# Graph convolution, graph attention, linear attention mixer and top-two expert feed-forward

A Trainium2 kernel in Tile, and a series of changes to it. Each change is traced through the code, then its result is given.

The kernel first sorts edges by destination block with VectorE and TensorE, scatters packed edges into eight DRAM `slots` tiles, and computes normalised node rows on VectorE and, with TensorE, the linear attention mix. Two edge passes then gather rows from `ytab` and `gtab` by indirect DMA, form one-hot matrices on VectorE, and add TensorE products into `acc` at a register-selected block. The feed-forward stage chooses two experts for each node, scatters the normalised rows into the DRAM tile `xs` at distinct slots, and loads 256 rows per trip as `xg` for two matmul layers with Gelu between them. Results go to `ys` and are gathered back into `xres`. Tile derives the semaphores from tracked accesses; the scatters into `xs` are declared free of dependencies within group "put", and manual dependencies also tie each `xg` load to them.

## The inputs

The reference program's inputs, by name, type and shape:

~~~text
x: float32 [6250, 256]
src: int32 [100000]
dst: int32 [100000]
L0_gnn_W1: float32 [256, 256]
L0_gnn_b1: float32 [256]
L0_gnn_W2: float32 [256, 256]
L0_gnn_att_src: float32 [256]
L0_gnn_att_dst: float32 [256]
L0_gnn_b2: float32 [256]
L0_mix_w_qkv: float32 [1536, 256]
L0_mix_w_out: float32 [256, 512]
L0_mix_b_out: float32 [256]
L0_ffn_Wg: float32 [256, 8]
L0_ffn_bg: float32 [8]
L0_ffn_W1: float32 [8, 256, 512]
L0_ffn_b1: float32 [8, 512]
L0_ffn_W2: float32 [8, 512, 256]
L0_ffn_b2: float32 [8, 256]
~~~

## The kernel

This version passes the check below.

~~~python
from contextlib import ExitStack
import concourse.bass as bass
import concourse.tile as tile
from concourse import mybir
from concourse._compat import with_exitstack
from concourse.masks import make_identity
FP = mybir.dt.float32
BF = mybir.dt.bfloat16
I32 = mybir.dt.int32
U16 = mybir.dt.uint16
AF = mybir.ActivationFunctionType
ALU = mybir.AluOpType
AX = mybir.AxisListType
PSUM = bass.MemoryType.PSUM
DVE = mybir.EngineType.DVE
ACT = mybir.EngineType.Activation
SP = mybir.EngineType.SP
P = 128
BIG = 1.0e30
def row_broadcast(ap, n):
    return bass.AP(tensor=ap.tensor, offset=ap.offset, ap=[[0, P], [1, n]])
@with_exitstack
def graph_block(
    ctx: ExitStack,
    tc: tile.TileContext,
    x: bass.AP,
    src: bass.AP,
    dst: bass.AP,
    gnn_W1: bass.AP,
    gnn_b1: bass.AP,
    gnn_W2: bass.AP,
    att_src: bass.AP,
    att_dst: bass.AP,
    gnn_b2: bass.AP,
    w_qkv: bass.AP,
    w_out: bass.AP,
    b_out: bass.AP,
    Wg: bass.AP,
    bg: bass.AP,
    f_W1: bass.AP,
    f_b1: bass.AP,
    f_W2: bass.AP,
    f_b2: bass.AP,
    out: bass.AP,
):
    nc = tc.nc
    N, D = x.shape
    E = src.shape[0]
    NX, _, H = f_W1.shape
    HEADS, DH = 8, 64
    INNER = HEADS * DH
    EPS = 1e-5
    NB = (N + P - 1) // P
    FULL = N // P
    LAST = N - FULL * P
    EP = 125
    EC = E // EP
    assert EP * EC == E and D == 2 * P and INNER == 4 * P and H == 4 * P
    G = 8
    NT = -(-((E + NB * (P - 1)) // P) // G) * G
    NGRP = NT // G
    NS = 8
    HT = NT // 2
    assert HT <= 512 and NB <= P
    PAIR = 2 * P
    NPAIR = (2 * N + NX * (PAIR - 1)) // PAIR
    NSLOT = NPAIR * PAIR
    def rows(i):
        return P if i < FULL else LAST
    const = ctx.enter_context(tc.tile_pool(name="const", bufs=1))
    keep = ctx.enter_context(tc.tile_pool(name="keep", bufs=1))
    dram = ctx.enter_context(tc.tile_pool(name="dram", bufs=1, space=bass.MemoryType.DRAM))
    ident = const.tile([P, P], FP, name="ident")
    make_identity(nc, ident)
    iota_f = const.tile([P, P], FP, name="iota_f")
    nc.gpsimd.iota(iota_f, pattern=[[1, P]], base=0, channel_multiplier=0, allow_small_or_imprecise_dtypes=True)
    iota_v = const.tile([P, P], FP, name="iota_v")
    nc.gpsimd.iota(iota_v, pattern=[[1, P]], base=P, channel_multiplier=0, allow_small_or_imprecise_dtypes=True)
    pcol = const.tile([P, 1], FP, name="pcol")
    nc.gpsimd.iota(pcol, pattern=[[0, 1]], base=0, channel_multiplier=1, allow_small_or_imprecise_dtypes=True)
    ones = const.tile([P, P], FP, name="ones")
    nc.vector.memset(ones, 1.0)
    eps_t = const.tile([P, 1], FP, name="eps_t")
    nc.vector.memset(eps_t, EPS)
    b1_bc = const.tile([P, D], FP, name="b1_bc")
    nc.scalar.dma_start(b1_bc, row_broadcast(gnn_b1, D))
    b2_bc = const.tile([P, D], FP, name="b2_bc")
    nc.scalar.dma_start(b2_bc, row_broadcast(gnn_b2, D))
    xres = keep.tile([P, NB, D], FP, name="xres")
    RW = D + 2
    dinv = keep.tile([P, NB], FP, name="dinv")
    srcidx = keep.tile([P, NT], I32, name="srcidx")
    dlx = keep.tile([P, NT], FP, name="dlx")
    pen = keep.tile([P, NT], FP, name="pen")
    blk_i = keep.tile([1, NT], I32, name="blk_i")
    OHT = keep.tile([NB, NT], FP, name="OHT")
    w2x = keep.tile([P, 2, D + 2], FP, name="w2x")
    ytab = dram.tile([N, D], FP, name="ytab")
    gtab = dram.tile([N, RW], FP, name="gtab")
    xs = dram.tile([NSLOT, D], FP, name="xs")
    slots = [dram.tile([P * NT, 1], I32, name=f"slots{k}") for k in range(NS)]
    with ExitStack() as s1:
        edge = s1.enter_context(tc.tile_pool(name="edge", bufs=1))
        e2 = s1.enter_context(tc.tile_pool(name="e2", bufs=2))
        dense = s1.enter_context(tc.tile_pool(name="dense", bufs=1))
        d2 = s1.enter_context(tc.tile_pool(name="d2", bufs=2))
        ps1 = s1.enter_context(tc.tile_pool(name="ps1", bufs=1, space=PSUM))
        dst_i = edge.tile([EP, EC], I32, name="dst_i")
        nc.sync.dma_start(dst_i, dst.rearrange("(p c) -> p c", c=EC))
        src_i = edge.tile([EP, EC], I32, name="src_i")
        nc.sync.dma_start(src_i, src.rearrange("(p c) -> p c", c=EC))
        XL = 12
        for i in range(0, FULL, XL):
            nc.sync.dma_start(
                xres[:, i : i + XL, :], x[i * P : (i + XL) * P, :].rearrange("(i p) d -> p i d", p=P)
            )
        nc.sync.dma_start(xres[:LAST, FULL, :], x[FULL * P :, :])
        nothing = dense.tile([P, 4 * D], FP, name="nothing")
        nc.gpsimd.memset(nothing, 0.0)
        nc.sync.dma_start(
            xs.rearrange("(p a r) d -> p a (r d)", p=P, r=4),
            nothing[:, None, :].to_broadcast([P, NSLOT // (4 * P), 4 * D]),
        )
        w1 = dense.tile([P, 2, D], FP, name="w1")
        nc.scalar.dma_start(w1, gnn_W1.rearrange("(k p) d -> p k d", p=P))
        nc.scalar.dma_start(w2x[:, :, 0:D], gnn_W2.rearrange("(k p) d -> p k d", p=P))
        att = dense.tile([P, 2, 2], FP, name="att")
        nc.scalar.dma_start(att[:, :, 0:1], att_src.rearrange("(k p x) -> p k x", p=P, x=1))
        nc.scalar.dma_start(att[:, :, 1:2], att_dst.rearrange("(k p x) -> p k x", p=P, x=1))
        wq = dense.tile([P, 4, D], FP, name="wq")
        nc.scalar.dma_start(wq, w_qkv[0:INNER, :].rearrange("(j p) c -> p j c", p=P))
        wo = dense.tile([P, 2, INNER], FP, name="wo")
        nc.scalar.dma_start(wo, w_out.rearrange("(o p) c -> p o c", p=P))
        bo = dense.tile([1, D], FP, name="bo")
        nc.scalar.dma_start(bo, b_out.rearrange("(x d) -> x d", x=1))
        merged = edge.tile([P, NT], I32, name="merged")
        nc.gpsimd.memset(merged, 0)
        for k in range(NS):
            nc.scalar.dma_start(slots[k].rearrange("(p t) x -> p (t x)", p=P), merged)
        blk_f = edge.tile([EP, EC], FP, name="blk_f")
        dl_i = edge.tile([EP, EC], I32, name="dl_i")
        dl_f = edge.tile([EP, EC], FP, name="dl_f")
        nc.vector.tensor_single_scalar(dl_i, dst_i, P - 1, op=ALU.bitwise_and)
        nc.vector.tensor_copy(dl_f, dl_i)
        nc.vector.tensor_single_scalar(dst_i, dst_i, 7, op=ALU.logical_shift_right)
        nc.vector.tensor_copy(blk_f, dst_i)
        pk = src_i
        nc.vector.tensor_scalar(pk, src_i, 8, P, op0=ALU.logical_shift_left, op1=ALU.bitwise_or)
        nc.vector.tensor_tensor(pk, pk, dl_i, op=ALU.bitwise_or)
        onesE = edge.tile([EP, EC], FP, name="onesE")
        nc.gpsimd.memset(onesE, 1.0)
        pos = edge.tile([EP, EC], FP, name="pos")
        nc.vector.memset(pos, 0.0)
        cnt = edge.tile([EP, NB], FP, name="cnt")
        for b in range(NB):
            oh = e2.tile([EP, EC], BF, name="oh")
            nc.vector.tensor_scalar(oh, blk_f, float(b), None, op0=ALU.is_equal)
            run = e2.tile([EP, EC], FP, name="run")
            nc.vector.tensor_tensor_scan(run, onesE, oh, 0.0, op0=ALU.mult, op1=ALU.add)
            nc.vector.copy_predicated(pos, oh.bitcast(U16), run)
            nc.scalar.copy(cnt[:, b : b + 1], run[:, EC - 1 : EC])
        upper = edge.tile([EP, EP], FP, name="upper")
        nc.vector.tensor_scalar(upper, iota_f[:EP, :EP], pcol[:EP], None, op0=ALU.is_gt)
        before = ps1.tile([EP, NB], FP, name="small")
        nc.tensor.matmul(before, upper, cnt, start=True, stop=True)
        base = edge.tile([EP, NB], FP, name="base")
        nc.vector.tensor_copy(base, before)
        total = ps1.tile([P, NB], FP, name="small")
        nc.tensor.matmul(total, ones[:EP, :], cnt, start=True, stop=True)
        nt_i = edge.tile([P, NB], I32, name="nt_i")
        nc.vector.tensor_scalar(nt_i, total, float(P - 1), None, op0=ALU.add)
        nc.vector.tensor_single_scalar(nt_i, nt_i, 7, op=ALU.logical_shift_right)
        bounds = edge.tile([P, 2, NB], FP, name="bounds")
        nt_f = edge.tile([P, NB], FP, name="nt_f")
        nc.vector.tensor_copy(nt_f, nt_i)
        nc.vector.tensor_tensor_scan(bounds[:, 1, :], ones[:, :NB], nt_f, 0.0, op0=ALU.mult, op1=ALU.add)
        nc.vector.tensor_sub(bounds[:, 0, :], bounds[:, 1, :], nt_f)
        nc.vector.scalar_tensor_tensor(
            base, bounds[:EP, 0, :], float(P), base, op0=ALU.mult, op1=ALU.add
        )
        nc.vector.tensor_scalar(base, base, -1.0, None, op0=ALU.add)
        for b in range(NB):
            oh = e2.tile([EP, EC], BF, name="oh")
            nc.vector.tensor_scalar(oh, blk_f, float(b), None, op0=ALU.is_equal)
            nc.vector.scalar_tensor_tensor(pos, oh, base[:, b : b + 1], pos, op0=ALU.mult, op1=ALU.add)
        pos_i = dst_i
        addr = edge.tile([EP, EC], I32, name="addr")
        nc.vector.tensor_copy(pos_i, pos)
        nc.vector.tensor_single_scalar(dl_i, pos_i, P - 1, op=ALU.bitwise_and)
        nc.vector.tensor_single_scalar(pos_i, pos_i, 7, op=ALU.logical_shift_right)
        nc.vector.scalar_tensor_tensor(addr, dl_i, float(NT), pos_i, op0=ALU.mult, op1=ALU.add)
        for c in range(EC):
            nc.gpsimd.indirect_dma_start(
                out=slots[c % NS][:, :],
                out_offset=bass.IndirectOffsetOnAxis(ap=addr[:, c : c + 1], axis=0),
                in_=pk[:, c : c + 1],
                in_offset=None,
            )
        nc.vector.memset(bounds[:, 1, NB - 1 : NB], 1.0e9)
        bcol = edge.tile([NB, 2], FP, name="bcol")
        for j in range(2):
            pt = ps1.tile([P, P], FP, name="small")
            nc.tensor.transpose(pt[:NB, :], bounds[:, j, :], ident)
            nc.vector.tensor_copy(bcol[:, j : j + 1], pt[:NB, 0:1])
        blk_t = edge.tile([P, NT], FP, name="blk_t")
        iota_t = blk_t[:NB, :]
        nc.gpsimd.iota(iota_t, pattern=[[1, NT]], base=0, channel_multiplier=0, allow_small_or_imprecise_dtypes=True)
        nc.vector.tensor_scalar(OHT, iota_t, bcol[:, 0:1], None, op0=ALU.is_ge)
        nc.vector.scalar_tensor_tensor(OHT, iota_t, bcol[:, 1:2], OHT, op0=ALU.is_lt, op1=ALU.mult)
        bval = edge.tile([NB, P], FP, name="bval")
        nc.vector.tensor_scalar(bval, ones[:NB, :], pcol[:NB], None, op0=ALU.mult)
        for h in range(2):
            pb = ps1.tile([P, HT], FP, name="small")
            nc.tensor.matmul(pb, bval, OHT[:, h * HT : (h + 1) * HT], start=True, stop=True)
            nc.vector.tensor_copy(blk_t[:, h * HT : (h + 1) * HT], pb)
        nc.vector.tensor_copy(blk_i, blk_t[0:1, :])
        nc.vector.memset(pen[:, 0:1], -BIG)
        nc.vector.tensor_tensor(pen[:, 1:], blk_t[:, 1:], blk_t[:, : NT - 1], op=ALU.not_equal)
        nc.vector.tensor_scalar(pen[:, 1:], pen[:, 1:], -BIG, None, op0=ALU.mult)
        iota_b = edge.tile([P, P], BF, name="iota_b")
        nc.vector.tensor_copy(iota_b, iota_f)
        deg = ps1.tile([P, NB], FP, name="deg")
        KD = 8
        for c0 in range(0, EC, KD):
            ohd = e2.tile([EP, KD, P], BF, name="ohd")
            ohb = e2.tile([EP, KD, NB], BF, name="ohb")
            nc.vector.tensor_tensor(
                ohb, iota_f[:EP, None, :NB].to_broadcast([EP, KD, NB]),
                blk_f[:, c0 : c0 + KD, None].to_broadcast([EP, KD, NB]), op=ALU.is_equal,
            )
            for k in range(KD):
                c = c0 + k
                nc.vector.tensor_scalar(ohd[:, k, :], iota_b[:EP], dl_f[:, c : c + 1], None, op0=ALU.is_equal)
                nc.tensor.matmul(deg, ohd[:, k, :], ohb[:, k, :], start=(c == 0), stop=(c == EC - 1))
        sdeg = edge.tile([P, NB], FP, name="sdeg")
        nc.scalar.activation(sdeg, deg, AF.Sqrt, bias=ones[:, 0:1], scale=1.0)
        nc.vector.reciprocal(dinv, sdeg)
        mv = dense.tile([P, NB, 2], FP, name="mv")
        nc.vector.memset(mv[:, NB - 1, :], 1.0)
        rstd = dense.tile([P, NB], FP, name="rstd")
        for i in range(NB):
            n = rows(i)
            st = d2.tile([P, 6], FP, name="st")
            nc.vector.bn_stats(st[:n], xres[:n, i, :])
            nc.vector.bn_aggr(mv[:n, i, :], st[:n])
        nc.scalar.activation(rstd, mv[:, :, 1], AF.Sqrt, bias=eps_t, scale=1.0)
        nc.vector.reciprocal(rstd, rstd)
        wkvT = dense.tile([P, 2, 2 * INNER], FP, name="wkvT")
        for j in range(8):
            wr = d2.tile([P, D], FP, name="wr")
            nc.scalar.dma_start(wr, w_qkv[INNER + j * P : INNER + (j + 1) * P, :])
            pt = ps1.tile([P, 2, P], FP, name="tp", bufs=2)
            for k in range(2):
                nc.tensor.transpose(pt[:, k, :], wr[:, k * P : (k + 1) * P], ident)
            nc.scalar.copy(wkvT[:, :, j * P : (j + 1) * P], pt)
        wmean = dense.tile([P, 2, 2 * HEADS], FP, name="wmean")
        for k in range(2):
            wk3 = wkvT[:, k, :].rearrange("p (h d) -> p h d", d=DH)
            nc.vector.tensor_reduce(wmean[:, k, :], wk3, AX.X, ALU.add)
            nc.vector.tensor_scalar(wmean[:, k, :], wmean[:, k, :], 1.0 / DH, None, op0=ALU.mult)
            nc.vector.tensor_tensor(
                wk3, wk3, wmean[:, k, :, None].to_broadcast([P, 2 * HEADS, DH]), op=ALU.subtract
            )
        woT = dense.tile([P, 4, D], FP, name="woT")
        for j in range(4):
            pt = ps1.tile([P, 2, P], FP, name="tp", bufs=2)
            for o in range(2):
                nc.tensor.transpose(pt[:, o, :], wo[:, o, j * P : (j + 1) * P], ident)
            nc.scalar.copy(woT[:, j, :], pt.rearrange("p o c -> p (o c)"))
        w2T = dense.tile([P, 2, D], FP, name="w2T")
        for o in range(2):
            pt = ps1.tile([P, 2, P], FP, name="tp", bufs=2)
            for k in range(2):
                nc.tensor.transpose(pt[:, k, :], w2x[:, k, o * P : (o + 1) * P], ident)
            nc.scalar.copy(w2T[:, o, :], pt.rearrange("p k c -> p (k c)"))
        for k in range(2):
            pa = ps1.tile([P, 2], FP, name="small")
            for o in range(2):
                nc.tensor.matmul(pa, w2T[:, o, k * P : (k + 1) * P], att[:, o, :], start=(o == 0), stop=(o == 1))
            nc.scalar.copy(w2x[:, k, D : D + 2], pa)
        def normed_T(i):
            n = rows(i)
            xn = d2.tile([P, D], FP, name="xn")
            nc.vector.tensor_scalar(
                xn[:n], xres[:n, i, :], mv[:n, i, 0:1], rstd[:n, i : i + 1], op0=ALU.subtract, op1=ALU.mult
            )
            pt = ps1.tile([P, 2, P], FP, name="tp", bufs=2)
            for k in range(2):
                nc.tensor.transpose(pt[:, k, :n], xn[:n, k * P : (k + 1) * P], ident[:n, :n])
            xnT = d2.tile([P, 2, P], FP, name="xnT")
            nc.scalar.copy(xnT[:, :, :n], pt[:, :, :n])
            return xnT
        dots = ps1.tile([P, 4, P], FP, name="dots")
        for i in range(NB):
            n = rows(i)
            xnT = normed_T(i)
            pw = ps1.tile([P, D], FP, name="xw")
            for k in range(2):
                nc.tensor.matmul(pw[:n], xnT[:, k, :n], w1[:, k, :], start=(k == 0), stop=(k == 1))
            y = d2.tile([P, D], FP, name="y")
            nc.vector.tensor_scalar(y[:n], pw[:n], dinv[:n, i : i + 1], None, op0=ALU.mult)
            nc.sync.dma_start(ytab[i * P : i * P + n, :], y[:n])
            kv = ps1.tile([P, 2, INNER], FP, name="kv")
            for k in range(2):
                for s in range(2):
                    nc.tensor.matmul(
                        kv[:n, s, :], xnT[:, k, :n], wkvT[:, k, s * INNER : (s + 1) * INNER],
                        start=(k == 0), stop=(k == 1),
                    )
            sq = d2.tile([P, 2, INNER], FP, name="sq")
            nc.scalar.activation(sq[:n], kv[:n], AF.Square)
            var = d2.tile([P, 2, HEADS], FP, name="var")
            nc.vector.tensor_reduce(
                var[:n].rearrange("p s h -> p (s h)"),
                sq[:n].rearrange("p s (h d) -> p (s h) d", d=DH), AX.X, ALU.add,
            )
            nc.vector.tensor_scalar(var[:n], var[:n], 1.0 / DH, EPS, op0=ALU.mult, op1=ALU.add)
            rr = d2.tile([P, HEADS], FP, name="rr")
            nc.vector.tensor_tensor(rr[:n], var[:n, 0, :], var[:n, 1, :], op=ALU.mult)
            nc.scalar.activation(rr[:n], rr[:n], AF.Sqrt)
            nc.vector.reciprocal(rr[:n], rr[:n])
            kk = d2.tile([P, INNER], FP, name="kk")
            nc.scalar.copy(kk[:n], kv[:n, 0, :])
            vv = d2.tile([P, INNER], FP, name="vv")
            nc.vector.tensor_tensor(
                vv[:n].rearrange("p (h d) -> p h d", d=DH),
                kv[:n, 1, :].rearrange("p (h d) -> p h d", d=DH),
                rr[:n, :, None].to_broadcast([n, HEADS, DH]), op=ALU.mult,
            )
            for j in range(4):
                nc.tensor.matmul(
                    dots[:, j, :], vv[:n, j * P : (j + 1) * P], kk[:n, j * P : (j + 1) * P],
                    start=(i == 0 and j == 0), stop=(i == NB - 1), skip_group_check=True,
                )
        dT = dense.tile([P, 4, P], FP, name="dT")
        nc.gpsimd.memset(dT, 0.0)
        for s in range(2):
            h = slice(s * DH, (s + 1) * DH)
            nc.vector.tensor_scalar(dT[h, :, h], dots[h, :, h], 1.0 / N, None, op0=ALU.mult)
        bp = dense.tile([P, 4, D], FP, name="bp")
        for j in range(4):
            pw = ps1.tile([P, D], FP, name="xw")
            nc.tensor.matmul(pw, dT[:, j, :], woT[:, j, :], start=True, stop=True)
            nc.scalar.copy(bp[:, j, :], pw)
        wm = dense.tile([P, 2, D], FP, name="wm")
        for k in range(2):
            pw = ps1.tile([P, D], FP, name="xw")
            for j in range(4):
                nc.tensor.matmul(pw, wq[:, j, k * P : (k + 1) * P], bp[:, j, :], start=(j == 0), stop=(j == 3))
            nc.scalar.copy(wm[:, k, :], pw)
        for i in range(NB):
            n = rows(i)
            xnT = normed_T(i)
            pw = ps1.tile([P, D], FP, name="xw")
            for k in range(2):
                nc.tensor.matmul(pw[:n], xnT[:, k, :n], wm[:, k, :], start=(k == 0), stop=False)
            nc.tensor.matmul(pw[:n], ones[0:1, :n], bo, start=False, stop=True)
            nc.vector.tensor_tensor(xres[:n, i, :], pw[:n], xres[:n, i, :], op=ALU.add)
        for k in range(NS):
            part = e2.tile([P, NT], I32, name="part")
            tc.keep_in_program_order(nc.sync.dma_start(part, slots[k].rearrange("(p t) x -> p (t x)", p=P)))
            if k == 0:
                tc.keep_in_program_order(nc.vector.tensor_copy(merged, part))
            else:
                tc.keep_in_program_order(nc.vector.tensor_tensor(merged, merged, part, op=ALU.bitwise_or))
        nc.vector.tensor_single_scalar(srcidx, merged, 8, op=ALU.logical_shift_right)
        nc.vector.tensor_single_scalar(merged, merged, 255, op=ALU.bitwise_and)
        nc.vector.tensor_copy(dlx, merged)
    def block_registers(g):
        _, v = nc.values_load_multi_w_load_instructions(
            blk_i[0:1, g * G : (g + 1) * G], engines=(DVE,), min_val=0, max_val=NB - 1,
            skip_runtime_bounds_check_because="each tile's block is a sum over a one-hot of NB blocks",
        )
        return v
    small = ctx.enter_context(tc.tile_pool(name="small", bufs=1))
    accp = tc.alloc_tile_pool(name="accp", bufs=1, side="right")
    acc = accp.tile([P, NB, RW], FP, name="acc")
    nc.vector.memset(acc[:, NB - 1, :], 0.0)
    nc.vector.memset(acc[:, :, 0:1], 1.0)
    nc.sync.dma_start(acc[:, :FULL, 1 : D + 1], ytab[: FULL * P, :].rearrange("(i p) d -> p i d", p=P))
    nc.sync.dma_start(acc[:LAST, FULL, 1 : D + 1], ytab[FULL * P :, :])
    with ExitStack() as s2:
        rp = s2.enter_context(tc.tile_pool(name="rp", bufs=3))
        sp = s2.enter_context(tc.tile_pool(name="sp", bufs=2))
        ps2 = s2.enter_context(tc.tile_pool(name="ps2", bufs=1, space=PSUM))
        for g in range(NGRP):
            R = rp.tile([P, G, D], FP, name="R")
            S = sp.tile([P, G, P], FP, name="S")
            blk = block_registers(g)
            for k in range(G):
                t = g * G + k
                nc.gpsimd.indirect_dma_start(
                    out=R[:, k, :], out_offset=None, in_=ytab[:, :],
                    in_offset=bass.IndirectOffsetOnAxis(ap=srcidx[:, t : t + 1], axis=0),
                )
            for k in range(G):
                t = g * G + k
                nc.vector.tensor_scalar(S[:, k, :], iota_v, dlx[:, t : t + 1], None, op0=ALU.is_equal)
                pa = ps2.tile([P, D], FP, name="agg", bufs=4)
                nc.tensor.matmul(pa, S[:, k, :], R[:, k, :], start=True, stop=True)
                a = acc[:, bass.ds(blk[k], 1), 1 : D + 1].rearrange("p x d -> p (x d)")
                nc.vector.tensor_tensor(a, pa, a, op=ALU.add)
        asad = sp.tile([P, 2, NB], FP, name="asad", bufs=1)
        nc.vector.memset(asad, 0.0)
        for i in range(NB):
            n = rows(i)
            h = sp.tile([P, D], FP, name="h")
            nc.vector.scalar_tensor_tensor(
                h, acc[:, i, 1 : D + 1], dinv[:, i : i + 1], b1_bc, op0=ALU.mult, op1=ALU.add
            )
            pt = ps2.tile([P, 2, P], FP, name="tp", bufs=2)
            for k in range(2):
                nc.tensor.transpose(pt[:, k, :], h[:, k * P : (k + 1) * P], ident)
            hT = sp.tile([P, 2, P], FP, name="hT")
            nc.scalar.activation(hT, pt, AF.Relu)
            pw = ps2.tile([P, D + 2], FP, name="pw", bufs=2)
            for k in range(2):
                nc.tensor.matmul(pw[:n], hT[:, k, :n], w2x[:, k, :], start=(k == 0), stop=(k == 1))
            nc.scalar.copy(acc[:n, i, 1:RW], pw[:n, 0 : D + 1])
            nc.vector.tensor_copy(asad[:n, :, i], pw[:n, D : D + 2])
            nc.sync.dma_start(gtab[i * P : i * P + n, :], acc[:n, i, :])
        lift = small.tile([P, 2, NT], FP, name="lift")
        for j in range(2):
            pt = ps2.tile([P, P], FP, name="tp", bufs=2)
            nc.tensor.transpose(pt[:NB, :], asad[:, j, :], ident)
            aT = sp.tile([NB, P], FP, name="aT")
            nc.vector.tensor_copy(aT, pt[:NB, :])
            for h in range(2):
                pl = ps2.tile([P, HT], FP, name="pw", bufs=2)
                nc.tensor.matmul(pl, aT, OHT[:, h * HT : (h + 1) * HT], start=True, stop=True)
                nc.scalar.copy(lift[:, j, h * HT : (h + 1) * HT], pl)
        low = sp.tile([P, 1], FP, name="low")
        nc.vector.tensor_reduce(low, asad[:, 0, :], AX.X, ALU.min)
        pt = ps2.tile([P, P], FP, name="tp", bufs=2)
        nc.tensor.transpose(pt[0:1, :], low, ident)
        low1 = sp.tile([1, 1], FP, name="low1")
        nc.vector.tensor_reduce(low1, pt[0:1, :], AX.X, ALU.min)
        nc.vector.tensor_scalar(low1, low1, -1.0, None, op0=ALU.add)
        pl = ps2.tile([P, 1], FP, name="pw", bufs=2)
        nc.tensor.matmul(pl, ones[0:1, :], low1, start=True, stop=True)
        lowb = small.tile([P, 1], FP, name="lowb")
        nc.vector.tensor_copy(lowb, pl)
    with ExitStack() as s3:
        rp = s3.enter_context(tc.tile_pool(name="rp3", bufs=3))
        sp = s3.enter_context(tc.tile_pool(name="sp3", bufs=2))
        ps3 = s3.enter_context(tc.tile_pool(name="ps3", bufs=1, space=PSUM))
        prevA = None
        for g in range(NGRP):
            ts = slice(g * G, (g + 1) * G)
            R = rp.tile([P, G, RW], FP, name="R")
            blk = block_registers(g)
            for k in range(G):
                t = g * G + k
                nc.gpsimd.indirect_dma_start(
                    out=R[:, k, :], out_offset=None, in_=gtab[:, :],
                    in_offset=bass.IndirectOffsetOnAxis(ap=srcidx[:, t : t + 1], axis=0),
                )
            ae = R[:, :, D + 1]
            asp = sp.tile([P, G], FP, name="asp")
            nc.vector.tensor_scalar(asp, ae, lowb, None, op0=ALU.subtract)
            W = sp.tile([P, G, P], FP, name="W")
            ST = sp.tile([P, G, P], FP, name="ST")
            mt = sp.tile([P, G], FP, name="mt")
            for h in range(0, G, 4):
                pt = ps3.tile([P, 4, P], FP, name="tp", bufs=2)
                for k in range(h, h + 4):
                    t = g * G + k
                    nc.vector.tensor_scalar(
                        W[:, k, :], iota_v, dlx[:, t : t + 1], asp[:, k : k + 1], op0=ALU.is_equal, op1=ALU.mult
                    )
                    nc.tensor.transpose(pt[:, k - h, :], W[:, k, :], ident)
                nc.vector.tensor_reduce(mt[:, h : h + 4], pt, AX.X, ALU.max)
                nc.scalar.activation(ST[:, h : h + 4, :], pt, AF.Sign)
            AM = sp.tile([P, 2, G], FP, name="AM")
            nc.vector.scalar_tensor_tensor(
                mt, mt, lowb, lift[:, 0, ts], op0=ALU.add, op1=ALU.max
            )
            nc.vector.tensor_tensor_scan(
                AM[:, 0, :], pen[:, ts], mt, 0.0 if prevA is None else prevA[:, 0, G - 1 : G],
                op0=ALU.add, op1=ALU.max,
            )
            if prevA is None:
                nc.vector.tensor_copy(AM[:, 1, 0:1], pen[:, 0:1])
            else:
                nc.vector.tensor_tensor(
                    AM[:, 1, 0:1], prevA[:, 0, G - 1 : G], pen[:, g * G : g * G + 1], op=ALU.add
                )
            nc.vector.tensor_tensor(
                AM[:, 1, 1:G], AM[:, 0, 0 : G - 1], pen[:, g * G + 1 : (g + 1) * G], op=ALU.add
            )
            nc.vector.tensor_tensor(AM[:, 1, :], AM[:, 1, :], lift[:, 0, ts], op=ALU.max)
            prevA = AM
            M = sp.tile([P, 2, G], FP, name="M")
            nc.vector.tensor_tensor(
                M, AM, lift[:, 1, None, ts].to_broadcast([P, 2, G]), op=ALU.add
            )
            nc.vector.scalar_tensor_tensor(M, M, 0.2, M, op0=ALU.mult, op1=ALU.max)
            corr = sp.tile([P, G], FP, name="corr")
            nc.vector.tensor_tensor(corr, M[:, 1, :], M[:, 0, :], op=ALU.subtract)
            nc.scalar.activation(corr, corr, AF.Exp)
            dm = sp.tile([P, G, 2], FP, name="dm")
            nc.vector.tensor_copy(dm[:, :, 0], lift[:, 1, ts])
            nc.vector.tensor_copy(dm[:, :, 1], M[:, 0, :])
            pe = ps3.tile([P, G, 2], FP, name="pe", bufs=2)
            for k in range(G):
                nc.tensor.matmul(pe[:, k, :], ST[:, k, :], dm[:, k, :], start=True, stop=True)
            z = sp.tile([P, G], FP, name="z")
            nc.vector.tensor_tensor(z, pe[:, :, 0], ae, op=ALU.add)
            nc.vector.scalar_tensor_tensor(z, z, 0.2, z, op0=ALU.mult, op1=ALU.max)
            nc.vector.tensor_tensor(z, z, pe[:, :, 1], op=ALU.subtract)
            nc.vector.tensor_scalar(z, z, 30.0, None, op0=ALU.min)
            nc.scalar.activation(z, z, AF.Exp)
            PW = sp.tile([P, G, P], FP, name="PW")
            for k in range(G):
                t = g * G + k
                nc.vector.tensor_scalar(
                    PW[:, k, :], iota_v, dlx[:, t : t + 1], z[:, k : k + 1], op0=ALU.is_equal, op1=ALU.mult
                )
                pa = ps3.tile([P, D + 1], FP, name="agg", bufs=4)
                nc.tensor.matmul(pa, PW[:, k, :], R[:, k, 0 : D + 1], start=True, stop=True)
                a = acc[:, bass.ds(blk[k], 1), 0 : D + 1].rearrange("p x d -> p (x d)")
                nc.vector.scalar_tensor_tensor(a, a, corr[:, k : k + 1], pa, op0=ALU.mult, op1=ALU.add)
    with ExitStack() as s4:
        wp = s4.enter_context(tc.tile_pool(name="wp", bufs=1))
        ps4 = s4.enter_context(tc.tile_pool(name="ps4", bufs=1, space=PSUM))
        HC = H // P
        wgs = wp.tile([P, 2, NX], FP, name="wgs")
        nc.sync.dma_start(wgs, Wg.rearrange("(k p) e -> p k e", p=P))
        bg_bc = wp.tile([P, NX], FP, name="bg_bc")
        nc.sync.dma_start(bg_bc, row_broadcast(bg, NX))
        fb2 = wp.tile([NX, D], FP, name="fb2")
        nc.sync.dma_start(fb2, f_b2)
        b1r = wp.tile([NX * HC, P], FP, name="b1r")
        nc.sync.dma_start(b1r, f_b1.rearrange("e (c p) -> (e c) p", p=P))
        b1T = wp.tile([P, HC, NX], FP, name="b1T")
        pt = ps4.tile([P, 2, P], FP, name="tp")
        nc.tensor.transpose(pt[:, 0, : NX * HC], b1r, ident[: NX * HC, : NX * HC])
        nc.scalar.copy(b1T, pt[:, 0, : NX * HC].rearrange("p (e c) -> p c e", c=HC))
        rs = wp.tile([P, NB], FP, name="rs")
        nc.vector.tensor_scalar(rs, acc[:, :, 0], 1e-16, None, op0=ALU.add)
        nc.vector.reciprocal(rs, rs)
        mv2 = wp.tile([P, NB, 2], FP, name="mv2")
        nc.vector.memset(mv2[:, NB - 1, :], 1.0)
        rstd2 = wp.tile([P, NB], FP, name="rstd2")
        with tc.tile_pool(name="xp", bufs=2) as xp:
            for i in range(NB):
                n = rows(i)
                h = xp.tile([P, D], FP, name="h")
                nc.vector.scalar_tensor_tensor(
                    h, acc[:, i, 1 : D + 1], rs[:, i : i + 1], b2_bc, op0=ALU.mult, op1=ALU.add
                )
                nc.vector.scalar_tensor_tensor(
                    xres[:n, i, :], h[:n], 0.0, xres[:n, i, :], op0=ALU.max, op1=ALU.add
                )
                st = xp.tile([P, 6], FP, name="st")
                nc.vector.bn_stats(st[:n], xres[:n, i, :])
                nc.vector.bn_aggr(mv2[:n, i, :], st[:n])
        accp.release()
        fp = s4.enter_context(tc.tile_pool(name="fp", bufs=2))
        nc.scalar.activation(rstd2, mv2[:, :, 1], AF.Sqrt, bias=eps_t, scale=1.0)
        nc.vector.reciprocal(rstd2, rstd2)
        ys = dram.tile([NSLOT, D], FP, name="ys")
        NG = NB * NX
        gp = s4.enter_context(tc.tile_pool(name="gp", bufs=1))
        gs = gp.tile([P, NB, NX], FP, name="gs")
        nc.vector.memset(gs[:, NB - 1, :], 0.0)
        def normed(i):
            n = rows(i)
            xn = fp.tile([P, D], FP, name="xn", bufs=4)
            nc.vector.tensor_scalar(
                xn[:n], xres[:n, i, :], mv2[:n, i, 0:1], rstd2[:n, i : i + 1], op0=ALU.subtract, op1=ALU.mult
            )
            return xn
        for i in range(NB):
            n = rows(i)
            xn = normed(i)
            pt = ps4.tile([P, 2, P], FP, name="tp")
            for k in range(2):
                nc.tensor.transpose(pt[:, k, :n], xn[:n, k * P : (k + 1) * P], ident[:n, :n])
            x2T = fp.tile([P, 2, P], FP, name="x2T")
            nc.scalar.copy(x2T[:, :, :n], pt[:, :, :n])
            pg = ps4.tile([P, NX], FP, name="pg")
            for k in range(2):
                nc.tensor.matmul(pg[:n], x2T[:, k, :n], wgs[:, k, :], start=(k == 0), stop=(k == 1))
            nc.vector.tensor_tensor(gs[:n, i, :], pg[:n], bg_bc[:n], op=ALU.add)
        iota8 = iota_f[:, None, 0:NX].to_broadcast([P, NB, NX])
        iota88 = gp.tile([P, NB, NX], FP, name="iota88")
        nc.vector.tensor_scalar(iota88, iota8, float(NX), None, op0=ALU.add)
        m1 = gp.tile([P, NB], FP, name="m1")
        eq = gp.tile([P, NB, NX], FP, name="eq")
        def first_max(oh):
            nc.vector.tensor_reduce(m1, gs, AX.X, ALU.max)
            nc.vector.tensor_tensor(eq, gs, m1[:, :, None].to_broadcast([P, NB, NX]), op=ALU.is_equal)
            nc.vector.scalar_tensor_tensor(eq, eq, -float(NX), iota88, op0=ALU.mult, op1=ALU.add)
            nc.vector.tensor_reduce(m1, eq, AX.X, ALU.min)
            nc.vector.tensor_tensor(oh, iota8, m1[:, :, None].to_broadcast([P, NB, NX]), op=ALU.is_equal)
        oh1 = gp.tile([P, NB, NX], FP, name="oh1")
        oh2 = gp.tile([P, NB, NX], FP, name="oh2")
        mask = gp.tile([P, NB, NX], FP, name="mask")
        first_max(oh1)
        nc.vector.scalar_tensor_tensor(gs, oh1, -BIG, gs, op0=ALU.mult, op1=ALU.add)
        first_max(oh2)
        nc.vector.tensor_tensor(mask, oh1, oh2, op=ALU.add)
        valid = gp.tile([P, 1], FP, name="valid")
        nc.vector.tensor_single_scalar(valid, pcol, float(LAST), op=ALU.is_lt)
        nc.vector.tensor_scalar(mask[:, NB - 1, :], mask[:, NB - 1, :], valid, None, op0=ALU.mult)
        upper4 = gp.tile([P, P], FP, name="upper4")
        nc.vector.tensor_scalar(upper4, iota_f, pcol, None, op0=ALU.is_gt)
        mflat = mask.rearrange("p i e -> p (i e)")
        before4 = ps4.tile([P, NB, NX], FP, name="py", bufs=3)
        nc.tensor.matmul(before4.rearrange("p i e -> p (i e)"), upper4, mflat, start=True, stop=True)
        total4 = ps4.tile([P, NB, NX], FP, name="py", bufs=3)
        nc.tensor.matmul(total4.rearrange("p i e -> p (i e)"), ones, mflat, start=True, stop=True)
        tot = gp.tile([P, NX, NB], FP, name="tot")
        nc.vector.tensor_copy(tot, total4.rearrange("p i e -> p e i"))
        go = gp.tile([P, NX, NB], FP, name="go")
        nc.vector.memset(go, 1.0)
        nc.vector.memset(go[:, :, 0:1], 0.0)
        cum = gp.tile([P, NX, NB], FP, name="cum")
        nc.vector.tensor_tensor_scan(
            cum.rearrange("p e i -> p (e i)"), go.rearrange("p e i -> p (e i)"), tot.rearrange("p e i -> p (e i)"),
            0.0, op0=ALU.mult, op1=ALU.add,
        )
        np_i = gp.tile([P, NX], I32, name="np_i")
        nc.vector.tensor_scalar(np_i, cum[:, :, NB - 1], float(PAIR - 1), None, op0=ALU.add)
        nc.vector.tensor_single_scalar(np_i, np_i, 8, op=ALU.logical_shift_right)
        np_f = gp.tile([P, NX], FP, name="np_f")
        nc.vector.tensor_copy(np_f, np_i)
        pend = gp.tile([P, NX], FP, name="pend")
        nc.vector.tensor_tensor_scan(pend, ones[:, :NX], np_f, 0.0, op0=ALU.mult, op1=ALU.add)
        pbase = gp.tile([P, NX], FP, name="pbase")
        nc.vector.tensor_sub(pbase, pend, np_f)
        nc.vector.tensor_sub(cum, cum, tot)
        nc.vector.scalar_tensor_tensor(
            cum, pbase[:, :, None].to_broadcast([P, NX, NB]), float(PAIR), cum, op0=ALU.mult, op1=ALU.add
        )
        slot = gp.tile([P, NB, NX], FP, name="slot")
        nc.vector.tensor_tensor(slot, before4, cum.rearrange("p e i -> p i e"), op=ALU.add)
        slot_i = []
        for s, oh in enumerate((oh1, oh2)):
            nc.vector.tensor_tensor(eq, oh, slot, op=ALU.mult)
            nc.vector.tensor_reduce(m1, eq, AX.X, ALU.add)
            si = gp.tile([P, NB], I32, name=f"slot{s}")
            nc.vector.tensor_copy(si, m1)
            slot_i.append(si)
        pe_f = gp.tile([1, NPAIR, NX], FP, name="pe_f")
        nc.vector.tensor_tensor(
            pe_f, iota_f[0:1, 0:NPAIR, None].to_broadcast([1, NPAIR, NX]),
            pend[0:1, None, :].to_broadcast([1, NPAIR, NX]), op=ALU.is_ge,
        )
        pe_s = gp.tile([1, NPAIR], FP, name="pe_s")
        nc.vector.tensor_reduce(pe_s, pe_f, AX.X, ALU.add)
        pe_i = gp.tile([1, NPAIR], I32, name="pe_i")
        nc.vector.tensor_scalar(pe_i, pe_s, float(NX - 1), None, op0=ALU.min)
        puts = []
        for i in range(NB):
            n = rows(i)
            xn = normed(i)
            for s in range(2):
                put = nc.gpsimd.indirect_dma_start(
                    out=xs[:, :], out_offset=bass.IndirectOffsetOnAxis(ap=slot_i[s][:n, i : i + 1], axis=0),
                    in_=xn[:n, :], in_offset=None,
                )
                tc.declare_no_dep(put.ins, group="put", reason="slots are distinct")
                tc.add_to_no_dep_group("put", put.ins)
                puts.append(put.ins)
        for i in range(NB):
            n = rows(i)
            pt = ps4.tile([P, 2, P], FP, name="tp")
            nc.tensor.transpose(pt[:NX, 0, :n], mask[:n, i, :], ident[:n, :n])
            mT = fp.tile([NX, P], FP, name="mT")
            nc.scalar.copy(mT[:, :n], pt[:NX, 0, :n])
            py = ps4.tile([P, D], FP, name="py", bufs=3)
            nc.tensor.matmul(py[:n], mT[:, :n], fb2, start=True, stop=True)
            nc.vector.tensor_tensor(xres[:n, i, :], py[:n], xres[:n, i, :], op=ALU.add)
        for q in range(NPAIR):
            _, (e,) = nc.values_load_multi_w_load_instructions(
                pe_i[0:1, q : q + 1], engines=(SP, ACT), min_val=0, max_val=NX - 1,
                skip_runtime_bounds_check_because="each pair's expert is clamped to the last",
            )
            w1q = fp.tile([P, 2, H], FP, name="w1q", bufs=3)
            nc.sync.dma_start(w1q, f_W1[bass.ds(e, 1)].rearrange("x (k p) h -> p (x k) h", p=P))
            w2q = fp.tile([P, HC, D], FP, name="w2q", bufs=3)
            nc.sync.dma_start(w2q, f_W2[bass.ds(e, 1)].rearrange("x (c p) d -> p (x c) d", p=P))
            xg = fp.tile([P, 2, D], FP, name="xg", bufs=3)
            got = nc.sync.dma_start(xg, xs[q * PAIR : (q + 1) * PAIR, :].rearrange("(j p) d -> p j d", p=P))
            for put in puts:
                tc.add_manual_dep(
                    got.ins, put.name, mybir.DependencyInfo(mybir.DependencyClass.Sync, mybir.DependencyReason.DATA),
                    reason="every row lies in its slot",
                )
            xT = fp.tile([P, 2, PAIR], FP, name="xT")
            for j in range(2):
                pt = ps4.tile([P, 2, P], FP, name="tp")
                for k in range(2):
                    nc.tensor.transpose(pt[:, k, :], xg[:, j, k * P : (k + 1) * P], ident)
                nc.vector.tensor_copy(xT[:, :, j * P : (j + 1) * P], pt)
            hT = fp.tile([P, HC, PAIR], FP, name="hT")
            for c in range(HC):
                ph = ps4.tile([P, PAIR], FP, name="ph", bufs=3)
                for k in range(2):
                    nc.tensor.matmul(
                        ph, w1q[:, k, c * P : (c + 1) * P], xT[:, k, :], start=(k == 0), stop=(k == 1)
                    )
                nc.scalar.activation(
                    hT[:, c, :], ph, AF.Gelu, bias=b1T[:, c, bass.ds(e, 1)], scale=1.0
                )
            yb = fp.tile([P, 2, D], FP, name="yb")
            for j in range(2):
                py = ps4.tile([P, D], FP, name="py", bufs=3)
                for c in range(HC):
                    nc.tensor.matmul(
                        py, hT[:, c, j * P : (j + 1) * P], w2q[:, c, :], start=(c == 0), stop=(c == HC - 1)
                    )
                nc.vector.tensor_copy(yb[:, j, :], py)
            nc.sync.dma_start(ys[q * PAIR : (q + 1) * PAIR, :].rearrange("(j p) d -> p j d", p=P), yb)
        for i in range(NB):
            n = rows(i)
            for s in range(2):
                yg = fp.tile([P, D], FP, name=f"yg{s}", bufs=3)
                nc.gpsimd.indirect_dma_start(
                    out=yg[:n, :], out_offset=None, in_=ys[:, :],
                    in_offset=bass.IndirectOffsetOnAxis(ap=slot_i[s][:n, i : i + 1], axis=0),
                )
                nc.vector.tensor_tensor(xres[:n, i, :], yg[:n], xres[:n, i, :], op=ALU.add)
            nc.sync.dma_start(out[i * P : i * P + n, :], xres[:n, i, :])
_INS = [
    "x", "src", "dst", "L0_gnn_W1", "L0_gnn_b1", "L0_gnn_W2", "L0_gnn_att_src", "L0_gnn_att_dst", "L0_gnn_b2",
    "L0_mix_w_qkv", "L0_mix_w_out", "L0_mix_b_out", "L0_ffn_Wg", "L0_ffn_bg", "L0_ffn_W1", "L0_ffn_b1",
    "L0_ffn_W2", "L0_ffn_b2",
]
_OUTS = [((6250, 256), "float32")]
def kernel(**inputs):
    import numpy as _np
    import concourse.bacc as _bacc
    import concourse.tile as _tile
    from concourse import mybir as _mybir
    from concourse.bass_utils import run_bass_kernel_spmd as _run
    nc = _bacc.Bacc("TRN2", target_bir_lowering=False, num_devices=1)
    arrays, args = {}, []
    for name in _INS:
        a = _np.ascontiguousarray(inputs[name])
        arrays[f"in_{name}_dram"] = a
        args.append(nc.dram_tensor(f"in_{name}_dram", a.shape, _mybir.dt.from_np(a.dtype), kind="ExternalInput").ap())
    for i, (shape, dtype) in enumerate(_OUTS):
        dt = _mybir.dt.from_np(_np.dtype(dtype))
        args.append(nc.dram_tensor(f"out_{i}_dram", shape, dt, kind="ExternalOutput").ap())
    with _tile.TileContext(nc) as tc:
        graph_block(tc, *args)
    r = _run(nc, [arrays], core_ids=[0])
    got = tuple(r.results[0][f"out_{i}_dram"] for i in range(len(_OUTS)))
    return got[0]
~~~

## The check

Each version is built for the chip and then run in the instruction-level simulator with its race detector on. The run must end, and the outputs must be finite and agree with the reference within bounds. A version can fail by a data race (a PSUM bank conflict among them), a semaphore race, a deadlock, NaN or inf, wrong values, a read of memory that it has not written, or a refusal by the build. The simulator fills memory that was never written with NaN and refuses most reads of bytes that still belong to an earlier tile. Tile gives a tile its slot at its first write; tiles of one tag take their slots in the order in which the code first writes them, while other ready work may be reordered; a deadlock over slots is found when the kernel is built.

## Change 1, to the kernel above

~~~diff
--- before.py
+++ after.py
@@ -652,7 +652,6 @@
         nc.vector.tensor_reduce(pe_s, pe_f, AX.X, ALU.add)
         pe_i = gp.tile([1, NPAIR], I32, name="pe_i")
         nc.vector.tensor_scalar(pe_i, pe_s, float(NX - 1), None, op0=ALU.min)
-        puts = []
         for i in range(NB):
             n = rows(i)
             xn = normed(i)
@@ -663,7 +662,6 @@
                 )
                 tc.declare_no_dep(put.ins, group="put", reason="slots are distinct")
                 tc.add_to_no_dep_group("put", put.ins)
-                puts.append(put.ins)
         for i in range(NB):
             n = rows(i)
             pt = ps4.tile([P, 2, P], FP, name="tp")
@@ -683,12 +681,7 @@
             w2q = fp.tile([P, HC, D], FP, name="w2q", bufs=3)
             nc.sync.dma_start(w2q, f_W2[bass.ds(e, 1)].rearrange("x (c p) d -> p (x c) d", p=P))
             xg = fp.tile([P, 2, D], FP, name="xg", bufs=3)
-            got = nc.sync.dma_start(xg, xs[q * PAIR : (q + 1) * PAIR, :].rearrange("(j p) d -> p j d", p=P))
-            for put in puts:
-                tc.add_manual_dep(
-                    got.ins, put.name, mybir.DependencyInfo(mybir.DependencyClass.Sync, mybir.DependencyReason.DATA),
-                    reason="every row lies in its slot",
-                )
+            nc.sync.dma_start(xg, xs[q * PAIR : (q + 1) * PAIR, :].rearrange("(j p) d -> p j d", p=P))
             xT = fp.tile([P, 2, PAIR], FP, name="xT")
             for j in range(2):
                 pt = ps4.tile([P, 2, P], FP, name="tp")
~~~

The change deletes the `puts` list and the `tc.add_manual_dep` calls that tied each load of `xg` from `xs` to every scatter in group "put". Two things are to be checked: whether every load of `xg` still waits for all the indirect DMAs that write `xs`, and whether `tc.declare_no_dep` and `tc.add_to_no_dep_group` lift only the ordering among the scatters themselves.

`xs` is written by one zero fill on the sync queue and by 98 scatters on the gpsimd queue, two for each of NB = 49 row blocks. Each scatter names `out=xs[:, :]`, the whole tile, because its rows come from `slot_i`. Each load reads the 256 rows `xs[q * PAIR : (q + 1) * PAIR, :]` of that tile and stands later in the code. Every scatter overlaps every load in the access history of `xs`, so Tile draws a read-after-write edge for each pair and enforces it by semaphore across the two queues. The deleted calls asked for these same edges.

`tc.declare_no_dep` and `tc.add_to_no_dep_group` receive `put.ins` and the group "put". The instruction of the load is handed to neither, and neither is that of the zero fill. Only pairs with both ends in "put" lose their edge, and those pairs write 2 * 6250 = 12500 distinct rows. Since no edge on `xs` orders one scatter behind another, none stands in for the rest, and each load keeps all 98 edges.

Verdict: it passes the check.

Result: the version passed the check.

## Change 2, to the kernel above

~~~diff
--- before.py
+++ after.py
@@ -663,7 +663,6 @@
                 )
                 tc.declare_no_dep(put.ins, group="put", reason="slots are distinct")
                 tc.add_to_no_dep_group("put", put.ins)
-                puts.append(put.ins)
         for i in range(NB):
             n = rows(i)
             pt = ps4.tile([P, 2, P], FP, name="tp")
~~~

The change drops `puts.append(put.ins)`, so `puts` stays empty and the loop around `tc.add_manual_dep` runs no iterations. Two things are to be checked: whether the tracked accesses to `xs` alone make each load of `xg` wait for every scatter in group "put", and whether each scatter, for its part, still lands after the zero fill of `xs` from `nothing`.

With `puts` empty, `for put in puts:` makes zero trips for each `q`, and `got` is issued without a manual edge. Its source is a 256-row slice of `xs`; the 98 earlier scatters each declare `xs[:, :]` as output, which contains every slice. Group "put" holds scatters only, so it has no pair made of a scatter and a load. The tracked read-after-write edges remain, and every load waits for all 98 completions before it reads a token's row.

The zero fill is the `nc.sync.dma_start` from `nothing` in the first stage, and it covers all NSLOT rows. The scatters go out on gpsimd, and both paths share the same DMA engines, which orders nothing: the Trainium skill's page "DMA: Bandwidth & Descriptors" says that only the full completion semaphore does. The fill's instruction is never given to `tc.declare_no_dep`, so the write-after-write edge from fill to each scatter stays. The removed manual edges ran from scatters to loads and never carried this order. Token rows keep `xn`, and unused slots keep zero.

Verdict: it passes the check.

Result: the version passed the check.

## Change 3, to the kernel above

~~~diff
--- before.py
+++ after.py
@@ -559,6 +559,7 @@
         fp = s4.enter_context(tc.tile_pool(name="fp", bufs=2))
         nc.scalar.activation(rstd2, mv2[:, :, 1], AF.Sqrt, bias=eps_t, scale=1.0)
         nc.vector.reciprocal(rstd2, rstd2)
+        xs = dram.tile([NSLOT, D], FP, name="xs")
         ys = dram.tile([NSLOT, D], FP, name="ys")
         NG = NB * NX
         gp = s4.enter_context(tc.tile_pool(name="gp", bufs=1))
~~~

The change allocates a second DRAM tile named `xs` just before `ys`, so the later scatters and the loads of `xg` use it instead of the tile filled from `nothing`. Two things are to be checked: whether every row of `xs` that a load of `xg` reads has been written in the new tile, and whether pool `dram` with `bufs=1` can hold that tile as well.

The zero fill from `nothing` runs in the first stage, when `xs` still names the first tile. After the added line, `out=xs[:, :]` in the scatters and the slice read into `xg` both name the new tile, whose only writers are the 98 scatters. They write 48 * 128 * 2 + 106 * 2 = 12500 rows. The loads cover NSLOT = NPAIR * 256 rows, with NPAIR = (12500 + NX * 255) // 256; even NX = 1 gives 49 pairs and 12544 rows. At least 44 loaded rows have no writer. They are the slots behind each expert's last token, since `np_i` rounds every count up to whole pairs of 256, and any whole pairs left behind the last expert's.

The new tile shares the name `xs` in a pool with `bufs=1`. The first tile's only accessor is the fill, which waits for no access to the new tile, so nothing circular arises. The zeros are writes of the earlier tile and give the new one no contents.

12500 is not a multiple of 256, so at least one pair is partly filled. The scatters finish, and the load of such a pair then takes its unwritten rows of `xs`, which the simulator holds as NaN.

Verdict: it produces NaN or inf.

Result: the version produced NaN or inf.

~~~text
NonfiniteError: xs_30128 has 46592 nan elements, 71.09375%
~~~
